# LSTM cell state in the four-layer residual stack: PSUM copies for the tanh, SBUF copies for the recurrence

A Trainium2 kernel in raw Bass, reviewed for correctness before it was run.

## The reference

~~~python
import numpy as np
import jax
import jax.numpy as jnp
def _softmax(x, axis=-1):
    return jax.nn.softmax(x, axis=axis)
def _gelu(x):
    return jax.nn.gelu(x, approximate=True)
def _silu(x):
    return jax.nn.silu(x)
def _sigmoid(x):
    return jax.nn.sigmoid(x)
def _layernorm(x, axis=-1, eps=1e-05):
    m = jnp.mean(x, axis=axis, keepdims=True)
    v = jnp.var(x, axis=axis, keepdims=True)
    return (x - m) / jnp.sqrt(v + eps)
def _scatter_add(tgt, idx, src, axis=0):
    return tgt.at[idx].add(src)
def _segment_sum(src, seg, n):
    return jax.ops.segment_sum(src, seg, n)
kernel_name = 'mk_cond_resid_d4_seqx_r2_8e0f27'
def setup_inputs(seed: int=0):
    np.random.seed(seed)
    _w = jnp.asarray
    def _rec_inputs():
        import jax
        import jax.numpy as jnp
        _rk = jax.random.key(seed)
        x = -7.109e-05 + 0.9999 * jax.random.normal(jax.random.fold_in(_rk, 1), (4, 1024, 512), jnp.float32)
        _lenS = 1024 - jax.random.randint(jax.random.fold_in(_rk, 7), (4,), 0, max(1, 1024 // 4) + 1, jnp.int32)
        _lenS2 = 1024 - jax.random.randint(jax.random.fold_in(_rk, 8), (4,), 0, max(1, 1024 // 4) + 1, jnp.int32)
        cond_1024 = 0.00191187 + 0.999416 * jax.random.normal(jax.random.fold_in(_rk, 11), (4, 512), jnp.float32)
        return (x, cond_1024)
    x, cond_1024 = _rec_inputs()
    def _L0_cond_setup():
        import jax, jax.numpy as jnp
        import numpy as np
        N, T, D, H = (128, 128, 512, 512)
        key = jax.random.key(seed)
        k1, k2, k3, k4 = jax.random.split(key, 4)
        x = jax.random.normal(k1, (N, T, D), dtype=jnp.float32)
        h0 = jax.random.normal(k2, (N, H), dtype=jnp.float32)
        Wx = jax.random.normal(k3, (D, H), dtype=jnp.float32) / jnp.sqrt(jnp.float32(D))
        Wh = jax.random.normal(k4, (H, H), dtype=jnp.float32) / jnp.sqrt(jnp.float32(H))
        b = jnp.zeros((H,), dtype=jnp.float32)
        return {'x': x, 'h0': h0, 'Wx': Wx, 'Wh': Wh, 'b': b}
    _L0_cond_all = _L0_cond_setup()
    _L0_cond_in = {k: v for k, v in _L0_cond_all.items() if k in ('Wx', 'Wh', 'b')}
    del _L0_cond_all
    def _L1_cond_setup():
        import jax, jax.numpy as jnp
        import numpy as np
        key = jax.random.key(seed)
        ks = jax.random.split(key, 8)
        B, L, D, N, K = (4, 2048, 512, 64, 4)
        return {'x': jax.random.normal(ks[0], (B, L, D), dtype=jnp.float32), 'conv_w': jax.random.normal(ks[1], (K, 1, D), dtype=jnp.float32) * 0.1, 'conv_b': jnp.zeros((D,), dtype=jnp.float32), 'Wp': jax.random.normal(ks[2], (D, 2 * N), dtype=jnp.float32) * (1.0 / np.sqrt(D)), 'bp': jnp.zeros((2 * N,), dtype=jnp.float32), 'Ws': jax.random.normal(ks[3], (D, N), dtype=jnp.float32) * (1.0 / np.sqrt(D)), 'bs': jnp.zeros((N,), dtype=jnp.float32), 'A_log': jax.random.normal(ks[4], (N,), dtype=jnp.float32) * 0.02, 'dt_log': jax.random.normal(ks[5], (N,), dtype=jnp.float32) * 0.02, 'Wo': jax.random.normal(ks[6], (N, D), dtype=jnp.float32) * (1.0 / np.sqrt(N)), 'bo': jnp.zeros((D,), dtype=jnp.float32)}
    _L1_cond_all = _L1_cond_setup()
    _L1_cond_in = {k: v for k, v in _L1_cond_all.items() if k in ('conv_b', 'Wp', 'bp', 'Ws', 'bs', 'A_log', 'dt_log', 'Wo', 'bo')}
    del _L1_cond_all
    def _L2_cond_setup():
        import jax, jax.numpy as jnp
        import numpy as np
        N, T, D, H = (64, 256, 512, 512)
        key = jax.random.key(seed)
        k1, k2, k3, k4 = jax.random.split(key, 4)
        x = jax.random.normal(k1, (N, T, D), dtype=jnp.float32)
        h0 = jax.random.normal(k2, (N, H), dtype=jnp.float32)
        Wx = jax.random.normal(k3, (D, 4 * H), dtype=jnp.float32) / np.sqrt(D)
        Wh = jax.random.normal(k4, (H, 4 * H), dtype=jnp.float32) / np.sqrt(H)
        b = jnp.zeros((4 * H,), dtype=jnp.float32)
        return {'x': x, 'h0': h0, 'Wx': Wx, 'Wh': Wh, 'b': b}
    _L2_cond_all = _L2_cond_setup()
    _L2_cond_in = {k: v for k, v in _L2_cond_all.items() if k in ('Wx', 'Wh', 'b')}
    del _L2_cond_all
    def _L3_cond_setup():
        import jax, jax.numpy as jnp
        import numpy as np
        B, T, D = (128, 32, 512)
        ADA, INTER, RANK = (512, 512, 8)
        LN_EPS = 1e-05
        def _layernorm(x, g, b):
            mu = jnp.mean(x, axis=-1, keepdims=True)
            var = jnp.var(x, axis=-1, keepdims=True)
            return (x - mu) * jax.lax.rsqrt(var + LN_EPS) * g + b
        key = jax.random.key(seed)
        ks = jax.random.split(key, 9)
        return {'x': jax.random.normal(ks[0], (B, T, D), dtype=jnp.float32), 'ada_emb': jax.random.normal(ks[1], (B, ADA), dtype=jnp.float32), 'base_layer': jax.random.normal(ks[2], (D, D), dtype=jnp.float32), 'w1': jax.random.normal(ks[3], (ADA, INTER), dtype=jnp.float32) * 0.02, 'b1': jnp.zeros((INTER,), dtype=jnp.float32), 'w2': jax.random.normal(ks[4], (INTER, 2 * D * RANK), dtype=jnp.float32) * 0.02, 'b2': jnp.zeros((2 * D * RANK,), dtype=jnp.float32), 'ln_g': jnp.ones((ADA,), dtype=jnp.float32), 'ln_b': jnp.zeros((ADA,), dtype=jnp.float32)}
    _L3_cond_all = _L3_cond_setup()
    _L3_cond_in = {k: v for k, v in _L3_cond_all.items() if k in ('base_layer', 'w1', 'b1', 'w2', 'b2', 'ln_g', 'ln_b')}
    del _L3_cond_all
    return {'x': x, 'cond_1024': cond_1024, 'L0_cond_Wx': _L0_cond_in['Wx'], 'L0_cond_Wh': _L0_cond_in['Wh'], 'L0_cond_b': _L0_cond_in['b'], 'L1_cond_conv_b': _L1_cond_in['conv_b'], 'L1_cond_Wp': _L1_cond_in['Wp'], 'L1_cond_bp': _L1_cond_in['bp'], 'L1_cond_Ws': _L1_cond_in['Ws'], 'L1_cond_bs': _L1_cond_in['bs'], 'L1_cond_A_log': _L1_cond_in['A_log'], 'L1_cond_dt_log': _L1_cond_in['dt_log'], 'L1_cond_Wo': _L1_cond_in['Wo'], 'L1_cond_bo': _L1_cond_in['bo'], 'L2_cond_Wx': _L2_cond_in['Wx'], 'L2_cond_Wh': _L2_cond_in['Wh'], 'L2_cond_b': _L2_cond_in['b'], 'L3_cond_base_layer': _L3_cond_in['base_layer'], 'L3_cond_w1': _L3_cond_in['w1'], 'L3_cond_b1': _L3_cond_in['b1'], 'L3_cond_w2': _L3_cond_in['w2'], 'L3_cond_b2': _L3_cond_in['b2'], 'L3_cond_ln_g': _L3_cond_in['ln_g'], 'L3_cond_ln_b': _L3_cond_in['ln_b']}
def reference(x, cond_1024, L0_cond_Wx, L0_cond_Wh, L0_cond_b, L1_cond_conv_b, L1_cond_Wp, L1_cond_bp, L1_cond_Ws, L1_cond_bs, L1_cond_A_log, L1_cond_dt_log, L1_cond_Wo, L1_cond_bo, L2_cond_Wx, L2_cond_Wh, L2_cond_b, L3_cond_base_layer, L3_cond_w1, L3_cond_b1, L3_cond_w2, L3_cond_b2, L3_cond_ln_g, L3_cond_ln_b):
    import jax
    import jax.numpy as jnp
    def _L0_cond_ref(x, h0, Wx, Wh, b):
        import jax, jax.numpy as jnp
        import numpy as np
        N, T, D, H = (128, 128, 512, 512)
        xW = jnp.einsum('ntd,dh->nth', x, Wx) + b
        def step(prev_h, xw_t):
            next_h = jnp.tanh(xw_t + prev_h @ Wh)
            return (next_h, next_h)
        _, hs = jax.lax.scan(step, h0, jnp.swapaxes(xW, 0, 1))
        return jnp.swapaxes(hs, 0, 1)
    def _L1_cond_ref(x, conv_w, conv_b, Wp, bp, Ws, bs, A_log, dt_log, Wo, bo):
        import jax, jax.numpy as jnp
        import numpy as np
        B, L, D = x.shape
        K = conv_w.shape[0]
        N = Ws.shape[1]
        x_pad = jnp.pad(x, ((0, 0), (K - 1, 0), (0, 0)))
        conv = conv_b + sum((x_pad[:, k:k + L, :] * conv_w[k, 0] for k in range(K)))
        proj = conv @ Wp + bp
        B_t = jax.nn.softplus(proj[..., :N])
        C_t = jnp.tanh(proj[..., N:])
        u = x @ Ws + bs
        A = -jax.nn.softplus(A_log)
        dt = jax.nn.softplus(dt_log)
        decay = 1.0 + dt * A
        def step(state, inputs):
            u_t, b_t, c_t = inputs
            state = decay * state + dt * b_t * u_t
            return (state, c_t * state)
        init = jnp.zeros((B, N), dtype=x.dtype)
        xs = tuple((jnp.swapaxes(a, 0, 1) for a in (u, B_t, C_t)))
        _, ys = jax.lax.scan(step, init, xs, unroll=4)
        y = jnp.swapaxes(ys, 0, 1)
        return y @ Wo + bo
    def _L2_cond_ref(x, h0, Wx, Wh, b):
        import jax, jax.numpy as jnp
        import numpy as np
        N, T, D, H = (64, 256, 512, 512)
        Hdim = h0.shape[1]
        xW = jnp.einsum('ntd,dg->ntg', x, Wx) + b
        c0 = jnp.zeros_like(h0)
        def step(carry, xw_t):
            prev_h, prev_c = carry
            A = xw_t + prev_h @ Wh
            i = jax.nn.sigmoid(A[:, 0:Hdim])
            f = jax.nn.sigmoid(A[:, Hdim:2 * Hdim])
            o = jax.nn.sigmoid(A[:, 2 * Hdim:3 * Hdim])
            g = jnp.tanh(A[:, 3 * Hdim:4 * Hdim])
            next_c = f * prev_c + i * g
            next_h = o * jnp.tanh(next_c)
            return ((next_h, next_c), next_h)
        _, hs = jax.lax.scan(step, (h0, c0), jnp.swapaxes(xW, 0, 1))
        return jnp.swapaxes(hs, 0, 1)
    def _L3_cond_ref(x, ada_emb, base_layer, w1, b1, w2, b2, ln_g, ln_b):
        import jax, jax.numpy as jnp
        import numpy as np
        B, T, D = (128, 32, 512)
        ADA, INTER, RANK = (512, 512, 8)
        LN_EPS = 1e-05
        def _layernorm(x, g, b):
            mu = jnp.mean(x, axis=-1, keepdims=True)
            var = jnp.var(x, axis=-1, keepdims=True)
            return (x - mu) * jax.lax.rsqrt(var + LN_EPS) * g + b
        b, t, d = x.shape
        ae = _layernorm(ada_emb, ln_g, ln_b)
        h = jax.nn.gelu(ae @ w1 + b1, approximate=False)
        xw = h @ w2 + b2
        x_a, x_b = jnp.split(xw, 2, axis=-1)
        x_a = x_a.reshape(b, d, RANK)
        x_b = x_b.reshape(b, d, RANK)
        layer = base_layer[None, :, :] + jnp.einsum('bdr,bkr->bdk', x_a, x_b)
        out = jnp.einsum('btc,bco->bto', x, layer)
        return x + out
    x = x + _L0_cond_ref(x, cond_1024, L0_cond_Wx, L0_cond_Wh, L0_cond_b)
    x = x + _L1_cond_ref(x, cond_1024[:, None, :], L1_cond_conv_b, L1_cond_Wp, L1_cond_bp, L1_cond_Ws, L1_cond_bs, L1_cond_A_log, L1_cond_dt_log, L1_cond_Wo, L1_cond_bo)
    x = x + _L2_cond_ref(x, cond_1024, L2_cond_Wx, L2_cond_Wh, L2_cond_b)
    x = x + _L3_cond_ref(x, cond_1024, L3_cond_base_layer, L3_cond_w1, L3_cond_b1, L3_cond_w2, L3_cond_b2, L3_cond_ln_g, L3_cond_ln_b)
    return x
_drawn_inputs = setup_inputs
def setup_inputs(seed=0):
    import zlib
    import numpy as np
    out = dict(_drawn_inputs(seed))
    spreads = {'L0_cond_b': (0.0, 0.1),
     'L1_cond_conv_b': (0.0, 0.1),
     'L1_cond_bp': (0.0, 0.1),
     'L1_cond_bs': (0.0, 0.1),
     'L1_cond_bo': (0.0, 0.1),
     'L2_cond_b': (0.0, 0.551),
     'L3_cond_b1': (0.0, 0.513),
     'L3_cond_b2': (0.0, 0.1),
     'L3_cond_ln_g': (1.0, 0.6),
     'L3_cond_ln_b': (0.0, 0.8)}
    factors = {'L1_cond_A_log': 7.019, 'L1_cond_dt_log': 4.992}
    for name, (base, spread) in spreads.items():
        noise = np.random.default_rng([zlib.crc32(name.encode()), seed]).standard_normal(out[name].shape)
        drawn = base * np.exp(spread * noise) if base else spread * noise
        out[name] = jnp.asarray(drawn.astype(out[name].dtype))
    for name, factor in factors.items():
        out[name] = (out[name] * factor).astype(out[name].dtype)
    return out
~~~

## The kernel before

This version passed the check below.

Parts that the change does not touch are left out, as marked.

~~~python
import numpy as np
import concourse.bass as bass
from concourse import mybir
from contextlib import ExitStack
F32 = mybir.dt.float32
F16 = mybir.dt.float16
U32 = mybir.dt.uint32
ALU = mybir.AluOpType
ACT = mybir.ActivationFunctionType
AX = mybir.AxisListType
RMAX = bass.bass_isa.ReduceOp.max
P = 128
NB, T, D = 4, 1024, 512
CT = 32
NCH = T // CT
TOK = NB * CT
KB = D // P
QC = 32
NQ = P // QC
G = 4
GB = G * KB
NS = 64
TAPS = 4
RANK = 8
LN_EPS = 1e-5
H_SCALE = 4096.0
R_SCALE = 8192.0
NH = 2
HB = KB // NH
HG = G * HB
HW = HG * QC
RW = KB * QC
LO = 16
XS = 2 * LO
PIECES = [(a, a + 4) for a in range(0, CT, 4)]
# ... lines 36 to 38 left out
WQ = W2C // NQ
DP = WQ // RANK
W2BUFS = 3
VROWS = 56
XT_STEP = 4
HALO_STEP = 14
OUT_STEPS = [5, 11, 28, 29]
OUT_FREE_STEP = 8
SSM_MMS = [("u", TAPS - 1, b) for b in range(KB)] + [(c, k, b) for c in "BC" for k in range(TAPS) for b in range(KB)]
SSM_CUTS = [0, 9, 18, 27, 36]
EXP_STEP = 2
SERIES_STEP = 3
CT_STEP = 5
L0_STEPS = [6, 7, 8, 10]
X1_STEP = 6
WO_STEP = 9
X2_STEP = 10
HOLD_STEPS = [30, 31]
HS = CT * NB // 2
HT = HS // 2
LOG1P = (1.9999999998028126, 0.66666679307440023, 0.39998690902876916, 0.28620722106320493, 0.21393250697162652, 0.24413067815745709)
ARRIVE_STEP = 20
L2_STEP = 12
W1_STEP = 1
GELU_STEP = 2
W2_STEPS = [5 + -(-5 * q // 4) for q in range(W2N)]
LMAX_STEP = 5
LMAX_W = 1024
LMAX_N = KB * G * D // LMAX_W
LSCALE_STEP = LMAX_STEP + LMAX_N
LSPLIT_STEP = LSCALE_STEP + 3
H0_STEPS = [LSPLIT_STEP + G * (k + 1) for k in range(KB)]
WPK_STEP = 3
CB_STEP = 9
SSM_PREP_STEP = CT - 1
LAYER_STEP = CT
FIRST_HOLD = 6
# ... lines 76 to 78 left out
FIRST_FULL, LAST_FULL = 4, NCH - 3
assert (LAST_FULL + 1 - FIRST_FULL) % 2 == 0
HEAD = list(range(0, FIRST_FULL))
TAIL = list(range(LAST_FULL + 1, NCH + 3))
def resid_stack_kernel(nc, x, cond, l0_Wx, l0_Wh, l0_b, conv_b, Wp, bp, Ws, bs, A_log, dt_log, Wo, bo,
                       l2_Wx, l2_Wh, l2_b, base, w1, b1, w2, b2, ln_g, ln_b, out):
    ctx = ExitStack()
    with ctx:
        def sb(name, shape, dt=F32):
            return ctx.enter_context(nc.sbuf_tensor(name, shape, dt))
        def pb(name):
            return ctx.enter_context(nc.psum_tensor(name, [P, 512], F32))
        def sem(name):
            return ctx.enter_context(nc.semaphore(name))
# ... lines 93 to 115 left out
        xscale_r = sb("rnn_in_scale", [P, 1])
        b_lsc = sb("b_lstm_scaled", [P, NH, G, HB])
        spt = sb("softplus_A_dt", [P, 2])
        decay = sb("decay", [P, CT])
# ... lines 120 to 129 left out
        def hidden(v):
            return v.rearrange("p (b t n) -> p b t n", b=KB, t=CT)
        HALO = TAPS - 1
        xrow = sb("x_rows", [P, D])
# ... lines 134 to 146 left out
        tr = [[sb(f"lstm_sums_{h}{e}", [P, HG, XS + NB]) for e in range(2)] for h in range(NH)]
        gate = [sb(f"lstm_gates_2c{h}", [P, G + 1, HB * NB]) for h in range(NH)]
        cell = [t[:, G, :] for t in gate]
        prod = [sb(f"lstm_ig_fc{h}", [P, 2, HB * NB]) for h in range(NH)]
        o_s = [sb(f"lstm_o_scaled{h}", [P, HB * NB]) for h in range(NH)]
        tc = [sb(f"lstm_tanh_c{h}", [P, HB * NB]) for h in range(NH)]
        zabs, zmax, ez, den, rden, sr, qr, bt, ct, drive, pol_a, pol_b, st_ = [
            stage[:, 3 * 512 + HS * q:3 * 512 + HS * (q + 1)] for q in range(13)]
        wpk = stage[:, 6 * 512:10 * 512].rearrange("p (k b c) -> p k b c", k=TAPS, b=KB)
        wo2 = stage[:, 10 * 512:11 * 512]
        y = stage[:, 11 * 512:11 * 512 + TOK].rearrange("p (t n) -> p t n", n=NB)
        states = st_.rearrange("p (t n) -> p t n", n=2)
        st0 = sb("state0", [P, 2])
        spw = sb("softplus_work", [P, 9, 2])
        whl32 = wxl
        xl_flat = [t[:, :, :, :].rearrange("p t g n -> p (t g n)") for t in xl]
        w1s = xl_flat[1].rearrange("p (k n) -> p k n", k=KB)
        w2s = [layer[:, q, :, :].rearrange("p k d -> p (k d)") for q in range(W2BUFS)]
        whr32 = layer[:, W2BUFS - 1, :, :]
        xw = xl_flat[0].rearrange("p (e r a d) -> p e r a d", e=2, r=RANK, d=DP)
        xab = sb("x_a", [RANK, NB, D])
        xbb = xl_flat[1][0:RANK, :].rearrange("p (n d) -> p n d", n=NB)
        baseI = layer[:, NB - 1, :, :]
        crow, lnc, lnq = [t[0:NB, :, :, :].rearrange("p b t n -> p (b t n)") for t in (x2, x2s[0], x3s[0])]
        stat = sb("ln_stat", [NB, 8])
        aeT = sb("aeT", [P, KB, QC])
        hmT = sb("hmT", [P, KB, QC])
        hm_arg = sb("hm_arg", [P, KB, QC])
        psL0, psL1, psR, psOut, psX, psS, psA, psB = [pb(n) for n in
            ("ps_lstm0", "ps_lstm1", "ps_rnn", "ps_out", "ps_x", "ps_ssm", "ps_lstm_in_a", "ps_lstm_in_b")]
        psL = (psL0, psL1)
        arg_r = psR[:, RW:RW + KB * NB].rearrange("p (g n) -> p g n", n=NB)
        arg = [psL0[:, HW + h * HG * NB:HW + (h + 1) * HG * NB].rearrange("p (g n) -> p g n", n=NB) for h in range(NH)]
        psI = (psA, psB)
        d_rnnw, d_rnnx, d_x0, d_rows, d_crow, d_lstmw, d_w1, d_wx, d_ssm, d_xab, d_base, d_b2 = [sem(n) for n in
            ("d_rnnw", "d_rnnx", "d_x0", "d_rows", "d_crow", "d_lstmw", "d_w1", "d_wx", "d_ssm", "d_xab", "d_base", "d_b2")]
        d_w2 = [sem(f"d_w2_{q}") for q in range(W2BUFS)]
        q_id, q_vec, q_cleared = [sem(n) for n in ("q_id", "vec_chain", "cleared")]
        (rows_mm, x0_mm, x0_t, xr0_mm, rmax, rmax_all, r_scaled, r_hi, r_split, rnn_h0_mm, ln_var, ln_std, ln_rows, ln_mm, ln_t,
         w1_mm, hm_t, hm_ready, w2_mm, xw_ready, lmax_s, lmax_all, l_scaled, l_src, l_hi, l_split, lstm_h0_mm, ab_exp,
         ssm_consts, layer_mm, layer_ready, wpk_ready, cb_mm, cb_ready, lmax_row, lmax_top) = [sem(n) for n in (
            "rows_mm", "x0_mm", "x0_ready", "xr0_mm", "rnn_max", "rnn_max_all", "rnn_scaled", "rnn_hi", "rnn_split", "rnn_h0_mm",
            "ln_var", "ln_std", "ln_rows", "ln_mm", "ln_ready", "w1_mm", "hm_arg_ready", "hm_ready", "w2_mm", "xw_ready", "lstm_max",
            "lstm_max_all", "lstm_scaled", "lstm_src", "lstm_hi", "lstm_split", "lstm_h0_mm", "ab_exp", "ssm_consts",
            "layer_mm", "layer_ready", "wpk_ready", "cb_mm", "cb_ready", "lstm_max_row", "lstm_max_top")]
        arrive = sem("engines_arrived")
        x_arrived = sem("x_arrived")
        go = {e: sem(f"go_{e}") for e in ("pe", "act", "vec", "pool")}
        names = [f"{n}{h}" for h in range(NH) for n in ("lstm_mm", "lstm_summed", "lstm_gated", "lstm_cell", "lstm_tanhc",
                                                        "lstm_h_ready", "lstm_in_ready")]
        names += ["rnn_mm", "rnn_x_filled", "rnn_summed", "rnn_tanh", "rnn_h_ready", "vec_done", "pool_done", "act_done",
                  "xT_mm", "xT_ready", "l0_mm", "l0_ready", "b_mm", "c_mm", "exp_ready", "ct_ready", "y_ready", "wo_mm",
                  "x2_ready", "l2_mm", "l2_ready", "out_mm", "out_ready", "out_stored", "x1_ready", "x3_ready", "next_x_arrived"]
        sets = [{n: sem(f"{n}_{e}") for n in names} for e in range(2)]
        set_range = []
        for e in range(2):
            nums = sorted(s.num for s in sets[e].values())
            assert nums == list(range(nums[0], nums[0] + len(nums)))
            set_range.append(range(nums[0], nums[-1] + 1))
        block = ctx.enter_context(nc.Block())
        def rows(w):
            return w.rearrange("(k p) n -> p k n", p=P)
        def pipeline(eng, body):
            for i in HEAD:
# ... lines 211 to 276 left out
        def _(pool):
# ... lines 278 to 286 left out
            def body(_i, par, known, w, p):
# ... lines 288 to 293 left out
                Q = nc.gpsimd
# ... lines 295 to 355 left out
        def _(act):
# ... lines 357 to 376 left out
            act.dma_start(xrow[:, :], x.rearrange("n (i t) d -> i n t d", t=CT)[1]).then_inc(x_arrived, 16)
            nc.scalar.activation(stat[:, 6:7], stat[:, 2:3], ACT.Tanh).then_inc(ln_std, 1)
            act.wait_ge(r_scaled, 1)
            for k in range(KB):
                nc.scalar.activation(whr[:, k, 0, :, :].rearrange("p j (b c) -> p j b c", b=KB),
                                     whr32[:, k, :].rearrange("p (b j c) -> p j b c", b=KB, c=QC),
                                     ACT.Identity, scale=wscale[:, 0:1]).then_inc(r_hi, 1)
            act.wait_ge(r_scaled, 2)
            for m in range(KB):
                act.wait_ge(xr0_mm, m // 2 + 1)
                nc.scalar.activation(xr[0][:, m, :, :], (psA, psB)[m // 2][:, TOK * m:TOK * (m + 1)].rearrange("p (t n) -> p t n", n=NB),
                                     ACT.Identity, bias=b_rsc[:, m:m + 1], scale=xscale_r[:, :]).then_inc(x0_t, 1)
            gate_scale = act.alloc_register("gate_scale")
            rnn_scale = act.alloc_register("rnn_scale")
            act.reg_load(rnn_scale, unscale[0:1, 0:1].bitcast(U32))
            A = nc.scalar
            def body(_i, par, known, w, p):
                S, S_last = sets[par], sets[1 - par]
                def hidden_layer():
                    act.wait_ge(hm_t, 1)
                    for m in range(KB):
                        A.activation(hmT[:, m, 0:NB], hm_arg[:, m, 0:NB], ACT.Gelu, bias=b1T[:, m:m + 1]).then_inc(hm_ready, 1)
                def low_rank_rows(g):
                    act.wait_ge(w2_mm, KB * (g + 1))
                    A.activation(xw[:, g // (W2G // 2), :, g % (W2G // 2), :],
                                 (psB, psOut)[g % 2][:, 0:WQ].rearrange("p (d r) -> p r d", r=RANK), ACT.Copy).then_inc(xw_ready, 1)
                def lstm_weights(u):
                    k, g = u // G, u % G
                    src = whl32[:, k, g * D:(g + 1) * D]
                    if u == 0:
                        act.wait_ge(l_scaled, 1)
                    A.activation(src, src, ACT.Identity, scale=lgate[:, g // (G - 1):g // (G - 1) + 1]).then_inc(l_src, 1)
                    act.wait_ge(l_src, u + 1)
                    for h in range(NH):
                        A.activation(whl[:, k, h, 0, :, g * HB * QC:(g + 1) * HB * QC].rearrange("p j (b c) -> p j b c", b=HB),
                                     src.rearrange("p (h b j c) -> p h j b c", h=NH, b=HB, j=NQ)[:, h], ACT.Copy).then_inc(l_hi, 1)
                def gates(h, s):
                    act.wait_ge(S[f"lstm_summed{h}"], s + 1)
                    A.activation(gate[h][:, 0:G, :].rearrange("p g q -> p (g q)"), psL0[:, HW + h * HG * NB:HW + (h + 1) * HG * NB],
                                 ACT.Tanh, scale=gate_scale).then_inc(S[f"lstm_gated{h}"], 1)
                def out_gate(h, s):
                    act.wait_ge(S[f"lstm_gated{h}"], s + 1)
                    A.activation(o_s[h][:, :], gate[h][:, 2, :], ACT.Copy, scale=H_SCALE, bias=H_SCALE)
                def tanh_cell(h, s):
                    act.wait_ge(S[f"lstm_cell{h}"], s + 1)
                    A.activation(tc[h][:, :], cell[h], ACT.Tanh, scale=0.5).then_inc(S[f"lstm_tanhc{h}"], 1)
                for s in range(CT):
                    if w["lstm"]:
                        gates(0, s)
                        out_gate(0, s)
                        gates(1, s)
                        tanh_cell(0, s)
                        out_gate(1, s)
                        tanh_cell(1, s)
                    if s == 0 and p["rnn"]:
                        act.wait_ge(S_last["x1_ready"], len(PIECES))
                    if w["rnn"]:
                        act.wait_ge(S["rnn_summed"], s + 1)
                        A.activation(hr[:, :, s, :], arg_r, ACT.Tanh, scale=rnn_scale).then_inc(S["rnn_tanh"], 1)
                    if s == ARRIVE_STEP:
                        act.sem_inc(arrive, 1)
                    if known == 0:
                        if s == GELU_STEP:
                            hidden_layer()
                        if s in W2_STEPS and W2_STEPS.index(s) % KB == KB - 1:
                            low_rank_rows(W2_STEPS.index(s) // KB)
                        if LSPLIT_STEP <= s < LSPLIT_STEP + KB * G:
                            lstm_weights(s - LSPLIT_STEP)
                        if WPK_STEP <= s < WPK_STEP + TAPS * KB // 2:
                            if s == WPK_STEP:
                                act.wait_ge(d_ssm, 16 * 4)
                            for u in range(2 * (s - WPK_STEP), 2 * (s - WPK_STEP + 1)):
                                k, b = u // KB, u % KB
                                A.activation(wpk[:, k, b, :], wp[:, b, :], ACT.Copy, scale=condT[:, b, k:k + 1]).then_inc(wpk_ready, 1)
                        if s == SSM_PREP_STEP - 1:
                            A.activation(spw[:, 0, :], ab, ACT.Abs).then_inc(ab_exp, 1)
                            act.wait_ge(ab_exp, 1)
                            A.activation(spw[:, 1, :], spw[:, 0, :], ACT.Exp, scale=-1.0).then_inc(ab_exp, 1)
                            act.reg_load(gate_scale, unscale[0:1, 1:2].bitcast(U32))
                    if w["l0"]:
# ... lines 457 to 461 left out
                        if s - 1 in L0_STEPS:
                            m = L0_STEPS.index(s - 1)
                            act.wait_ge(S["l0_mm"], m + 1)
                            A.activation(xr[1 - par][:, m, :, :],
                                         (psA, psX if known == 0 else psB)[m % 2][:, TOK * m:TOK * (m + 1)].rearrange("p (t n) -> p t n", n=NB),
                                         ACT.Identity, bias=b_rsc[:, m:m + 1], scale=xscale_r[:, :]).then_inc(S["l0_ready"], 1)
                    if w["mid"]:
                        if s == EXP_STEP:
                            act.wait_ge(S["b_mm"], 1)
                            A.activation(zabs, psS[:, 0:HS], ACT.Abs, bias=b_BC[:, 0:1]).then_inc(S["act_done"], 1)
                            act.wait_ge(S["act_done"], 1)
                            A.activation(ez, zabs, ACT.Exp, scale=-1.0).then_inc(S["exp_ready"], 1)
                        if s == EXP_STEP + 1:
                            A.activation(zmax, psS[:, 0:HS], ACT.Relu, bias=b_BC[:, 0:1]).then_inc(S["exp_ready"], 1)
                        if s == CT_STEP:
                            act.wait_ge(S["c_mm"], 1)
                            A.activation(ct, psB[:, 0:HS], ACT.Tanh, bias=b_BC[:, 1:2]).then_inc(S["ct_ready"], 1)
                        if X2_STEP <= s < X2_STEP + 2:
                            act.wait_ge(S["wo_mm"], 1)
# ... lines 481 to 483 left out
                        if s == X2_STEP + 2:
                            act.wait_ge(S["x2_ready"], KB)
                            if p["lstm"]:
                                act.wait_ge(S_last["x3_ready"], len(PIECES))
                            A.activation(x2s[1 - par], x2[:, :, :, :], ACT.Copy, scale=2 * H_SCALE)
                        if L2_STEP < s <= L2_STEP + GB:
# ... lines 490 to 493 left out
                            A.activation(xl[1 - par][:, :, h * HG + g * HB + hb, :],
                                         psI[b % 2][:, TOK * b:TOK * (b + 1)].rearrange("p (t n) -> p t n", n=NB), ACT.Identity,
                                         bias=b_lsc[:, h, g, hb:hb + 1],
                                         scale=xscale[:, g // (G - 1):g // (G - 1) + 1]).then_inc(S["l2_ready"], 1)
                    if p["out"] and s == OUT_FREE_STEP:
                        act.wait_ge(S_last["out_stored"], 16 * NB)
                    if w["out"] and s == OUT_STEPS[-1] + 1:
                        act.wait_ge(S["out_mm"], 1)
                        A.activation(orow[:, :], psOut[:, :], ACT.Copy, scale=0.5 / H_SCALE).then_inc(S["out_ready"], 1)
                next_chunk(act, "act")
            pipeline(act, body)
        @block.vector
        def _(vec):
# ... lines 507 to 512 left out
            V = nc.vector
            CLEAR = [hrs[:, :, :], hls[:, :, :], cell[0], cell[1], st0[:, :], x1T[0][:, :, :, :], psL0[:, :], psL1[:, :], psR[:, :],
# ... lines 515 to 524 left out
            prep(V.reduce_sum(stat[:, 4:5], lnq[:, :], axis=AX.X))
            V.tensor_scalar(stat[:, 2:3], stat[:, 4:5], 1.0 / D, LN_EPS, ALU.mult, ALU.add).then_inc(ln_var, 1)
            vec.wait_ge(d_rnnw, 16)
            V.tensor_reduce(wmax[:, 0:1], whr32.rearrange("p k n -> p (k n)"), AX.X, ALU.max, apply_absolute_value=True).then_inc(rmax, 1)
# ... lines 529 to 556 left out
            for k in range(KB):
                V.tensor_scalar(aeT[:, k, 0:NB], psS[:, 64 + NB * k:64 + NB * (k + 1)], ln_gT[:, k:k + 1], ln_bT[:, k:k + 1],
                                ALU.mult, ALU.add).then_inc(ln_t, 1)
            def prepare(r):
                if r == W1_STEP:
                    vec.wait_ge(w1_mm, 1)
                    V.transpose(hm_arg[:, :, :], psB[:, 0:RW].rearrange("p (g c) -> p g c", c=QC)).then_inc(hm_t, 1)
                if LMAX_STEP <= r < LMAX_STEP + LMAX_N:
                    u = r - LMAX_STEP
# ... lines 566 to 571 left out
                if r == LSCALE_STEP:
                    vec.wait_ge(lmax_row, 1)
                    V.tensor_reduce(wmaxa[0:1, 1:2], psL1[0:1, 0:P], AX.X, ALU.max).then_inc(lmax_top, 1)
                if r == LSCALE_STEP + 1:
                    vec.wait_ge(lmax_all, 1)
# ... lines 577 to 597 left out
                if r == CB_STEP + 1:
                    vec.wait_ge(cb_mm, 1)
                    V.tensor_tensor(b_BC[:, :], nvec[:, 0:2], psL0[:, 0:2], ALU.add).then_inc(cb_ready, 1)
                if SSM_PREP_STEP <= r < SSM_PREP_STEP + 4:
                    a_exp, a_max, a_den, a_s, a_q, a_0, a_1 = [spw[:, q, :] for q in range(1, 8)]
                    if r == SSM_PREP_STEP:
                        vec.wait_ge(ab_exp, 2)
                        prep(V.tensor_scalar(a_max, ab, 0.0, None, ALU.max), wait=False)
                        prep(V.tensor_scalar(a_den, a_exp, 2.0, None, ALU.add))
                        prep(V.reciprocal(a_den, a_den))
                    if r == SSM_PREP_STEP + 1:
                        prep(V.tensor_tensor(a_s, a_exp, a_den, ALU.mult))
                        prep(V.tensor_tensor(a_q, a_s, a_s, ALU.mult))
                        prep(V.tensor_scalar(a_0, a_q, LOG1P[5], None, ALU.mult))
                        prep(V.scalar_tensor_tensor(out=a_1, in0=a_0, scalar=LOG1P[4], in1=a_q, op0=ALU.add, op1=ALU.mult))
                    if r == SSM_PREP_STEP + 2:
                        prep(V.scalar_tensor_tensor(out=a_0, in0=a_1, scalar=LOG1P[3], in1=a_q, op0=ALU.add, op1=ALU.mult))
                        prep(V.scalar_tensor_tensor(out=a_1, in0=a_0, scalar=LOG1P[2], in1=a_q, op0=ALU.add, op1=ALU.mult))
                        prep(V.scalar_tensor_tensor(out=a_0, in0=a_1, scalar=LOG1P[1], in1=a_q, op0=ALU.add, op1=ALU.mult))
                        prep(V.scalar_tensor_tensor(out=a_1, in0=a_0, scalar=LOG1P[0], in1=a_s, op0=ALU.add, op1=ALU.mult))
                    if r == SSM_PREP_STEP + 3:
                        prep(V.tensor_tensor(spt[:, :], a_1, a_max, ALU.add))
                        prep(V.tensor_tensor(decay1[:, :], spt[:, 0:1], spt[:, 1:2], ALU.mult))
                        prep(V.tensor_scalar(decay1[:, :], decay1[:, :], -1.0, 1.0, ALU.mult, ALU.add))
                        prep(V.memset(decay[:, :], 1.0))
                        V.tensor_scalar(decay[:, :], decay[:, :], decay1[:, :], None, ALU.mult).then_inc(ssm_consts, 1)
                if r == LAYER_STEP:
                    vec.wait_ge(d_base, 16)
                    vec.wait_ge(q_id, 2)
                    for b in range(KB):
                        d = baseI[:, b, P * b:P * (b + 1)]
                        prep(V.scalar_tensor_tensor(out=d, in0=ident[:, :], scalar=2.0, in1=d, op0=ALU.mult, op1=ALU.add), wait=(b == KB - 1))
                if r > LAYER_STEP and (r - LAYER_STEP) % 2 == 1:
                    u = (r - LAYER_STEP) // 2
                    vec.wait_ge(layer_mm, u + 1)
                    V.tensor_tensor(layer[:, u // KB, u % KB, :], psOut[:, :], baseI[:, u % KB, :], ALU.add
                                    ).then_inc(layer_ready, 1)
            def body(_i, par, known, w, p):
                S, S_last = sets[par], sets[1 - par]
                n = [0]
                def mark(ins):
                    n[0] += 1
                    ins.then_inc(S["vec_done"], 1)
                    return n[0]
                def half(t, h):
                    return t[:, h * HB:(h + 1) * HB]
                def transpose(h, s):
                    if known == 2 and s == 0:
                        vec.wait_ge(lstm_h0_mm, KB)
                    if s == 0:
                        vec.wait_ge(S[f"lstm_in_ready{h}"], 1)
                    vec.wait_ge(S[f"lstm_mm{h}"], s + 1)
                    return mark(V.transpose(tr[h][s % 2][:, :, 0:QC], psL[h][:, 0:HW].rearrange("p (g c) -> p g c", c=QC)))
                def reduce(h, s, at):
                    vec.wait_ge(S["vec_done"], at)
                    three = tr[h][s % 2][:, :, :].rearrange("p g (s n) -> p g s n", n=NB)[:, :, 0:XS // NB + 1:LO // NB, :]
                    V.tensor_reduce(arg[h], three.rearrange("p g s n -> p g n s"), AX.X, ALU.add
                                    ).then_inc(S[f"lstm_summed{h}"], 1)
                def products(h, s):
                    vec.wait_ge(S[f"lstm_gated{h}"], s + 1)
                    return mark(V.scalar_tensor_tensor(out=prod[h][:, :, :], in0=gate[h][:, 0:2, :], scalar=1.0,
                                                       in1=gate[h][:, G - 1:G + 1, :], op0=ALU.add, op1=ALU.mult))
                def new_cell(h, at):
                    vec.wait_ge(S["vec_done"], at)
                    V.scalar_tensor_tensor(out=cell[h], in0=prod[h][:, 1, :], scalar=0.5, in1=prod[h][:, 0, :],
                                           op0=ALU.mult, op1=ALU.add).then_inc(S[f"lstm_cell{h}"], 1)
                def next_x_filled(h, s):
                    if s + 1 < CT:
                        vec.wait_ge(S[f"lstm_in_ready{h}"], s + 2)
                def tanh_done(h, s):
                    vec.wait_ge(S[f"lstm_tanhc{h}"], s + 1)
                o3 = [t[:, :].rearrange("p (b n) -> p b n", b=HB) for t in o_s]
                t3 = [t[:, :].rearrange("p (b n) -> p b n", b=HB) for t in tc]
                def h_part(h, s):
                    return mark(V.tensor_tensor(half(hl, h)[:, :, s, :], o3[h], t3[h], ALU.mult))
                def hi_part(h):
                    return mark(V.tensor_tensor(half(hls, h)[:, :, 0:NB], o3[h], t3[h], ALU.mult))
                def lo_part(h, s, at):
                    vec.wait_ge(S["vec_done"], at)
                    V.tensor_tensor(half(hls, h)[:, :, LO:LO + NB], half(hl, h)[:, :, s, :], half(hls, h)[:, :, 0:NB], ALU.subtract
                                    ).then_inc(S[f"lstm_h_ready{h}"], 1)
                def ssm_stage(s, part):
                    if s == SERIES_STEP and part == 0:
                        vec.wait_ge(S["exp_ready"], 1)
                        m_den[0] = mark(V.tensor_scalar(den, ez, 2.0, None, ALU.add))
                    if s == SERIES_STEP and part == 2:
                        vec.wait_ge(S["vec_done"], m_den[0])
                        mark(V.reciprocal(rden[:, 0:HT], den[:, 0:HT]))
                    if s == SERIES_STEP + 1 and part == 0:
                        m_den[0] = mark(V.reciprocal(rden[:, HT:HS], den[:, HT:HS]))
                    if s == SERIES_STEP + 1 and part == 2:
                        vec.wait_ge(S["vec_done"], m_den[0])
                        at = mark(V.tensor_tensor(sr, ez, rden, ALU.mult))
                        vec.wait_ge(S["vec_done"], at)
                        m_q[0] = mark(V.tensor_tensor(qr, sr, sr, ALU.mult))
                    if s == SERIES_STEP + 2 and part == 0:
                        vec.wait_ge(S["vec_done"], m_q[0])
                        m_p[0] = mark(V.tensor_scalar(pol_a, qr, LOG1P[5], None, ALU.mult))
                    if s == SERIES_STEP + 2 and part == 2:
                        series(pol_b, pol_a, LOG1P[4], qr)
# ... lines 698 to 703 left out
                    if s == SERIES_STEP + 4 and part == 0:
                        vec.wait_ge(S["exp_ready"], 2)
                        vec.wait_ge(S["vec_done"], m_p[0])
                        m_p[0] = mark(V.tensor_tensor(bt, pol_b, zmax, ALU.add))
                    if s == SERIES_STEP + 4 and part == 2:
                        vec.wait_ge(S["vec_done"], m_p[0])
                        at = mark(V.scalar_tensor_tensor(out=drive, in0=psS[:, HS:2 * HS], scalar=b_u, in1=bt, op0=ALU.add, op1=ALU.mult))
                        vec.wait_ge(S["vec_done"], at)
                        scan(0)
                    if s == SERIES_STEP + 5 and part == 0:
                        m_p[0] = scan(1)
                    if s == SERIES_STEP + 5 and part == 2:
                        vec.wait_ge(S["vec_done"], m_p[0])
                        vec.wait_ge(S["ct_ready"], 1)
                        mark(V.tensor_copy(st0[:, :], states[:, CT - 1, :]))
                        if known == 1:
                            vec.wait_ge(q_id, 3)
# ... lines 721 to 725 left out
                def series(out_, in_, c, x_):
                    vec.wait_ge(S["vec_done"], m_p[0])
                    m_p[0] = mark(V.scalar_tensor_tensor(out=out_, in0=in_, scalar=c, in1=x_, op0=ALU.add, op1=ALU.mult))
                def scan(j):
                    dv = drive.rearrange("p (t n) -> p t n", n=2)
                    return mark(V.tensor_tensor_scan(states[:, :, j], decay[:, :], dv[:, :, j], st0[:, j:j + 1], ALU.mult, ALU.add))
                m_den, m_q, m_p = [0], [0], [0]
                def transpose_rnn(s):
# ... lines 734 to 736 left out
                    vec.wait_ge(S["rnn_mm"], s + 1)
                    return mark(V.transpose(tr_r[s % 2][:, :, 0:QC], psR[:, 0:RW].rearrange("p (g c) -> p g c", c=QC)))
                def reduce_rnn(s, at):
                    vec.wait_ge(S["vec_done"], at)
                    three = tr_r[s % 2][:, :, :].rearrange("p g (s n) -> p g s n", n=NB)[:, :, 0:XS // NB + 1:LO // NB, :]
                    V.tensor_reduce(arg_r, three.rearrange("p g s n -> p g n s"), AX.X, ALU.add).then_inc(S["rnn_summed"], 1)
                for s in range(CT):
                    if s == ARRIVE_STEP:
                        vec.sem_inc(arrive, 1)
                    if w["mid"] and not w["lstm"]:
                        ssm_stage(s, 0)
                    if w["lstm"]:
                        at = transpose(0, s)
                        reduce(0, s, at)
                        at = transpose(1, s)
                        p_at = products(0, s)
                        reduce(1, s, at)
                        new_cell(0, p_at)
                        if w["rnn"]:
                            r_at = transpose_rnn(s)
                        p_at = products(1, s)
                        tanh_done(0, s)
                        h_part(0, s)
                        next_x_filled(0, s)
                        at = hi_part(0)
                        new_cell(1, p_at)
                        lo_part(0, s, at)
                        if w["mid"]:
                            ssm_stage(s, 0)
                        tanh_done(1, s)
                        hi_part(1)
                        next_x_filled(1, s)
                        at = h_part(1, s)
                        if w["rnn"]:
                            reduce_rnn(s, r_at)
                        lo_part(1, s, at)
                    elif w["rnn"]:
                        r_at = transpose_rnn(s)
                        reduce_rnn(s, r_at)
                    if w["mid"]:
                        ssm_stage(s, 2)
                    if w["rnn"]:
                        vec.wait_ge(S["rnn_tanh"], s + 1)
                        at = mark(V.tensor_scalar(hrs[:, :, 0:NB], hr[:, :, s, :], R_SCALE, None, ALU.mult))
                        vec.wait_ge(S["vec_done"], at)
                        V.scalar_tensor_tensor(out=hrs[:, :, LO:LO + NB], in0=hr[:, :, s, :], scalar=R_SCALE, in1=hrs[:, :, 0:NB],
                                               op0=ALU.mult, op1=ALU.subtract).then_inc(S["rnn_h_ready"], 1)
                    if known in (0, 1):
                        prepare(CT * known + s)
                next_chunk(vec, "vec")
            pipeline(vec, body)
        @block.tensor
        def _(pe):
            mm = nc.tensor.matmul
            def hold(n, bank=psS):
                for _ in range(n):
                    mm(bank[:, 3 * TOK:4 * TOK], ident[:, :], ident[:, :], start=True, stop=True)
            pe.wait_ge(q_id, 2)
            hold(FIRST_HOLD, psOut)
            pe.wait_ge(d_x0, 16)
            for b in range(KB):
                last = x_transpose(mm, xrow, psX, ident, b)
            last.then_inc(x0_mm, 1)
            pe.wait_ge(d_rows, 16 * 12)
            mm(psS[:, 0:VROWS], vrow[:, :], ident[0:VROWS, 0:VROWS], start=True, stop=True).then_inc(rows_mm, 1)
            for h in range(2):
                mm(psS[NS * h:NS * (h + 1), VROWS:VROWS + 5], nrow[:, :], ident[0:5, 0:5], start=True, stop=True,
                   tile_position=(0, NS * h)).then_inc(rows_mm, 1)
            hold(FIRST_HOLD, psOut)
            pe.wait_ge(x0_t, 1)
            pe.wait_ge(d_rnnx, 16)
            for m in range(KB):
                for k in range(KB):
                    last = rnn_in(mm, wxr, xT[0], (psA, psB)[m // 2], m, k)
                if m % 2 == 1:
                    last.then_inc(xr0_mm, 1)
            pe.wait_ge(ln_rows, 1)
# ... lines 814 to 816 left out
            def light(r):
                s = r % CT
                if r < CT:
                    return (r > 0 and s not in (XT_STEP, CB_STEP) and r not in W2_STEPS and r not in H0_STEPS
                            and s not in L0_STEPS)
                return s == X2_STEP + 1
            def prepare(r):
                if r == W1_STEP:
# ... lines 825 to 827 left out
                    for k in range(KB):
                        for j in range(NQ):
                            last = mm(psB[QC * j:QC * (j + 1), 0:RW], aeT[:, k, :], w1s[:, k, :].rearrange("p (b j c) -> p j b c", j=NQ, c=QC)[:, j],
                                      start=(k == 0), stop=(k == KB - 1), tile_position=(0, QC * j))
                    last.then_inc(w1_mm, 1)
# ... lines 833 to 858 left out
                if r == LSCALE_STEP:
                    pe.wait_ge(lmax_s, 1)
                    mm(psL1[0:1, 0:P], wmax[:, 1:2], ident[:, :], start=True, stop=True).then_inc(lmax_row, 1)
                if r == LSCALE_STEP + 1:
                    pe.wait_ge(lmax_top, 1)
                    mm(psL1[:, P:P + 1], ident[0:1, 0:1].to_broadcast([1, P]), wmaxa[0:1, 1:2], start=True, stop=True).then_inc(lmax_all, 1)
                if r in H0_STEPS:
                    k = H0_STEPS.index(r)
# ... lines 867 to 885 left out
            def body(_i, par, known, w, p):
                S, S_last = sets[par], sets[1 - par]
                for s in range(CT):
# ... lines 889 to 961 left out
                    if w["mid"] and s < len(SSM_CUTS) - 1:
# ... lines 963 to 968 left out
                        for q in range(SSM_CUTS[s], SSM_CUTS[s + 1]):
# ... lines 970 to 972 left out
                            for h in range(2):
                                o_ = dict(u=psS[NS * h:NS * (h + 1), HS:2 * HS], B=psS[NS * h:NS * (h + 1), 0:HS],
                                          C=psB[NS * h:NS * (h + 1), 0:HS])[c]
# ... lines 976 to 1033 left out
N_CLEAR = 13
_INS = ['x', 'cond_1024', 'L0_cond_Wx', 'L0_cond_Wh', 'L0_cond_b', 'L1_cond_conv_b', 'L1_cond_Wp', 'L1_cond_bp',
# ... lines 1036 to 1038 left out
def kernel(**inputs):
# ... lines 1040 to 1043 left out
    for name in _INS:
        a = np.ascontiguousarray(inputs[name])
        arrays[f"in_{name}"] = a
        args.append(nc.dram_tensor(f"in_{name}", a.shape, mybir.dt.from_np(a.dtype), kind="ExternalInput").ap())
    out = nc.dram_tensor("out_0", (NB, T, D), F32, kind="ExternalOutput").ap()
# ... lines 1049 to 1052 left out
~~~

## The change

The tanh of the new LSTM cell state sits on the critical path of every step, and ScalarE is closer to PSUM than to SBUF. The change therefore has VectorE write the new cell into spare PSUM columns, `cell_p`, and ScalarE takes its tanh from there. The copy that the next step needs in `gate[h][:, G, :]` is recomputed from the same products at the end of the step by `keep_cell`, off the critical path. A wait at the end of the chunk closes the last copy before the semaphore set changes.

~~~diff
--- before.py
+++ after.py
@@ -177,8 +177,9 @@
         psL = (psL0, psL1)
         arg_r = psR[:, RW:RW + KB * NB].rearrange("p (g n) -> p g n", n=NB)
         arg = [psL0[:, HW + h * HG * NB:HW + (h + 1) * HG * NB].rearrange("p (g n) -> p g n", n=NB) for h in range(NH)]
         psI = (psA, psB)
+        cell_p = [psL1[:, HW:HW + HB * NB], psR[:, RW + KB * NB:RW + KB * NB + HB * NB]]
         d_rnnw, d_rnnx, d_x0, d_rows, d_crow, d_lstmw, d_w1, d_wx, d_ssm, d_xab, d_base, d_b2 = [sem(n) for n in
             ("d_rnnw", "d_rnnx", "d_x0", "d_rows", "d_crow", "d_lstmw", "d_w1", "d_wx", "d_ssm", "d_xab", "d_base", "d_b2")]
         d_w2 = [sem(f"d_w2_{q}") for q in range(W2BUFS)]
         q_id, q_vec, q_cleared = [sem(n) for n in ("q_id", "vec_chain", "cleared")]
@@ -418,9 +419,9 @@
                     act.wait_ge(S[f"lstm_gated{h}"], s + 1)
                     A.activation(o_s[h][:, :], gate[h][:, 2, :], ACT.Copy, scale=H_SCALE, bias=H_SCALE)
                 def tanh_cell(h, s):
                     act.wait_ge(S[f"lstm_cell{h}"], s + 1)
-                    A.activation(tc[h][:, :], cell[h], ACT.Tanh, scale=0.5).then_inc(S[f"lstm_tanhc{h}"], 1)
+                    A.activation(tc[h][:, :], cell_p[h], ACT.Tanh, scale=0.5).then_inc(S[f"lstm_tanhc{h}"], 1)
                 for s in range(CT):
                     if w["lstm"]:
                         gates(0, s)
                         out_gate(0, s)
@@ -658,10 +659,13 @@
                     return mark(V.scalar_tensor_tensor(out=prod[h][:, :, :], in0=gate[h][:, 0:2, :], scalar=1.0,
                                                        in1=gate[h][:, G - 1:G + 1, :], op0=ALU.add, op1=ALU.mult))
                 def new_cell(h, at):
                     vec.wait_ge(S["vec_done"], at)
-                    V.scalar_tensor_tensor(out=cell[h], in0=prod[h][:, 1, :], scalar=0.5, in1=prod[h][:, 0, :],
+                    V.scalar_tensor_tensor(out=cell_p[h], in0=prod[h][:, 1, :], scalar=0.5, in1=prod[h][:, 0, :],
                                            op0=ALU.mult, op1=ALU.add).then_inc(S[f"lstm_cell{h}"], 1)
+                def keep_cell(h):
+                    return mark(V.scalar_tensor_tensor(out=cell[h], in0=prod[h][:, 1, :], scalar=0.5, in1=prod[h][:, 0, :],
+                                                       op0=ALU.mult, op1=ALU.add))
                 def next_x_filled(h, s):
                     if s + 1 < CT:
                         vec.wait_ge(S[f"lstm_in_ready{h}"], s + 2)
                 def tanh_done(h, s):
@@ -769,8 +773,10 @@
                         at = h_part(1, s)
                         if w["rnn"]:
                             reduce_rnn(s, r_at)
                         lo_part(1, s, at)
+                        keep_cell(0)
+                        kept_at = keep_cell(1)
                     elif w["rnn"]:
                         r_at = transpose_rnn(s)
                         reduce_rnn(s, r_at)
                     if w["mid"]:
@@ -782,8 +788,10 @@
                         V.scalar_tensor_tensor(out=hrs[:, :, LO:LO + NB], in0=hr[:, :, s, :], scalar=R_SCALE, in1=hrs[:, :, 0:NB],
                                                op0=ALU.mult, op1=ALU.subtract).then_inc(S["rnn_h_ready"], 1)
                     if known in (0, 1):
                         prepare(CT * known + s)
+                if w["lstm"]:
+                    vec.wait_ge(S["vec_done"], kept_at)
                 next_chunk(vec, "vec")
             pipeline(vec, body)
         @block.tensor
         def _(pe):
~~~

## The check

The check is the build for the chip, then a run in the instruction-level simulator with its race detector on. The run must end, and the outputs must be finite and agree with the reference within bounds. The ways it can end:

A. it passes
B. a data race: two accesses to the same memory (SBUF, PSUM or DRAM) that nothing orders, a PSUM bank conflict among them
C. a semaphore race: a wait that different increments can meet, or an increment or clear that is not ordered with a wait and can change what the wait sees
D. deadlock or hang: instructions wait on each other for ever, whether the build finds the cycle, the simulator stops, or the run times out
E. NaN or inf turns up in an output or on the way
F. wrong values: finite, but they differ from the reference by more than the check allows
G. a read of memory that was never written or still holds another tile's data, or an access out of bounds
H. the build refuses the kernel: no space, an operand or instruction that the hardware rules do not allow, or a check of the builder such as low-precision accumulation
I. the chip stops the program with an error

## The review, before the run

**Placement.** HB\*NB = 8, HW = 256 and RW = 128. `cell_p[0]` is psL1 columns 256–263, beside the LSTM sums in 0–255. `cell_p[1]` is psR columns 144–151, after `arg_r` in 128–143. Nothing overlaps by address. The Trainium skill's page "PSUM — Partial Sum Buffer" says a collision goes by bank and quadrant, so the question is who else is in psL1 and psR at that moment.

**psL1.**
- `new_cell(0, s)` follows `transpose(1, s)` in VectorE order, and that waits `lstm_mm1 >= s + 1`. TensorE's writes for step s are complete.
- ScalarE reads after `lstm_cell0`. Meanwhile VectorE touches only psR (`transpose_rnn`) and SBUF until `tanh_done(0, s)`.
- TensorE's writes for step s+1 use `hls`. The earliest release is `lstm_h_ready0` from `lo_part(0, s, at)`, which comes after `tanh_done(0, s)`. Starting both banks on half 0's blocks is still late enough.
- The maximum search and the h0 products use psL0 and psL1 in `known` 0 and 1. The LSTM starts at `known == 2`.

**psR.**
- With the RNN active, `transpose_rnn(s)` waits `rnn_mm >= s + 1` and precedes `new_cell(1, s)`.
- ScalarE's previous read of psR was the RNN tanh of step s-1. VectorE waited for it with `vec.wait_ge(S["rnn_tanh"], s + 1)`.
- `reduce_rnn` writes psR only after `tanh_done(1, s)`, so it cannot meet ScalarE's read of `cell_p[1]`.
- The next RNN matmuls need `rnn_h_ready`, issued later still. In the tail without the RNN, the visible code shows no other writer of psR.

**Written bits and stale data.** A starting matmul clears bits and leaves data alone. Each PSUM cell is written after its bank's group ends and read before the next group begins. `arg` and `arg_r` already live this way.

**SBUF cell, RAW.** The old code got completion of `cell[h]` through `lstm_tanhc`; that no longer covers it.
- `keep_cell` is marked on `vec_done`.
- In step s+1, `transpose(0)` takes a later mark and `reduce(0, s, at)` waits for it, before `products(0)`. Only VectorE increments this counter, in order, so reaching that count needs both copies complete.
- Across a chunk the counter changes set. `vec.wait_ge(S["vec_done"], kept_at)` completes the last copies on the old set before that; for the cell itself `reduce(0, 0, at)` in the next chunk also waits for a mark later than both copies.

**SBUF cell, WAR.** `products(h, s)` read the old cell, and `new_cell` waited for its mark. ScalarE's `gates` writes rows 0–3 of `gate[h]` only; the cell is row 4. ScalarE no longer reads row 4.

**prod.** `prod[0]` and `prod[1]` are each rewritten only by `products` of the next step, after both copies. `keep_cell` needs no wait of its own, because `new_cell` already waited for the same products.

**Semaphores.** `vec_done` gains 2 per step, 64 per chunk. LSTM and RNN steps go from 10 to 12 marks, so 320 becomes 384 plus the SSM marks. Every wait uses a value returned by `mark`, so none is left with an old number. The last increments are waited for before `next_chunk`, hence before VectorE's `arrive` in the next chunk. A later clear of the old set stays ordered. `lstm_cell` still gets one increment per step.

**Deadlock.** `keep_cell` adds no wait, and the end wait counts only instructions already issued. `kept_at` is set wherever `w["lstm"]` holds.

**Rules and numerics.** The output is fp32 in PSUM and both tensor inputs are in SBUF, so the PSUM write-width and one-PSUM-input rules hold. Shapes are [128, 8] throughout. Both copies use the same fp32 operation on the same operands. The first step still reads `cell` from `CLEAR`.

**Least trust.** The elided TensorE body deserves the least trust. A clock-keeping `hold` aimed at psL1 or psR during LSTM steps would collide. Its default bank is psS, the calls shown use psOut, and the recurrent sums already occupy these two banks.

Chances: A 90%, B 5%, C 1%, D 1%, E 0.5%, F 1%, G 0.5%, H 0.5%, I 0.5%.

Forecast: A.

## The result

The version passed the check. It also gave the right result on a Trainium2 chip.

## An earlier try

An earlier version of this change failed with a semaphore race:

~~~text
SemaphoreRace: SP (I-314) clears semaphore 220:vec_done_1 from 320 to 0 but is not ordered after these increments of it, which may then land after it:
  DVE (I-17158) (incremented it to 319)
  DVE (I-17159) (incremented it to 320)
~~~

From that version to this one:

~~~diff
--- before.py
+++ after.py
@@ -657,20 +657,20 @@
                 def products(h, s):
                     vec.wait_ge(S[f"lstm_gated{h}"], s + 1)
                     return mark(V.scalar_tensor_tensor(out=prod[h][:, :, :], in0=gate[h][:, 0:2, :], scalar=1.0,
                                                        in1=gate[h][:, G - 1:G + 1, :], op0=ALU.add, op1=ALU.mult))
                 def new_cell(h, at):
                     vec.wait_ge(S["vec_done"], at)
                     V.scalar_tensor_tensor(out=cell_p[h], in0=prod[h][:, 1, :], scalar=0.5, in1=prod[h][:, 0, :],
                                            op0=ALU.mult, op1=ALU.add).then_inc(S[f"lstm_cell{h}"], 1)
                 def keep_cell(h):
-                    mark(V.scalar_tensor_tensor(out=cell[h], in0=prod[h][:, 1, :], scalar=0.5, in1=prod[h][:, 0, :],
-                                                op0=ALU.mult, op1=ALU.add))
+                    return mark(V.scalar_tensor_tensor(out=cell[h], in0=prod[h][:, 1, :], scalar=0.5, in1=prod[h][:, 0, :],
+                                                       op0=ALU.mult, op1=ALU.add))
                 def next_x_filled(h, s):
                     if s + 1 < CT:
                         vec.wait_ge(S[f"lstm_in_ready{h}"], s + 2)
                 def tanh_done(h, s):
                     vec.wait_ge(S[f"lstm_tanhc{h}"], s + 1)
                 o3 = [t[:, :].rearrange("p (b n) -> p b n", b=HB) for t in o_s]
                 t3 = [t[:, :].rearrange("p (b n) -> p b n", b=HB) for t in tc]
                 def h_part(h, s):
                     return mark(V.tensor_tensor(half(hl, h)[:, :, s, :], o3[h], t3[h], ALU.mult))
@@ -769,32 +769,34 @@
                             ssm_stage(s, 0)
                         tanh_done(1, s)
                         hi_part(1)
                         next_x_filled(1, s)
                         at = h_part(1, s)
                         if w["rnn"]:
                             reduce_rnn(s, r_at)
                         lo_part(1, s, at)
                         keep_cell(0)
-                        keep_cell(1)
+                        kept_at = keep_cell(1)
                     elif w["rnn"]:
                         r_at = transpose_rnn(s)
                         reduce_rnn(s, r_at)
                     if w["mid"]:
                         ssm_stage(s, 2)
                     if w["rnn"]:
                         vec.wait_ge(S["rnn_tanh"], s + 1)
                         at = mark(V.tensor_scalar(hrs[:, :, 0:NB], hr[:, :, s, :], R_SCALE, None, ALU.mult))
                         vec.wait_ge(S["vec_done"], at)
                         V.scalar_tensor_tensor(out=hrs[:, :, LO:LO + NB], in0=hr[:, :, s, :], scalar=R_SCALE, in1=hrs[:, :, 0:NB],
                                                op0=ALU.mult, op1=ALU.subtract).then_inc(S["rnn_h_ready"], 1)
                     if known in (0, 1):
                         prepare(CT * known + s)
+                if w["lstm"]:
+                    vec.wait_ge(S["vec_done"], kept_at)
                 next_chunk(vec, "vec")
             pipeline(vec, body)
         @block.tensor
         def _(pe):
             mm = nc.tensor.matmul
             def hold(n, bank=psS):
                 for _ in range(n):
                     mm(bank[:, 3 * TOK:4 * TOK], ident[:, :], ident[:, :], start=True, stop=True)
             pe.wait_ge(q_id, 2)
~~~

## Which parts matter

Each of these was run through the same check:

- the change without its part at lines 422 to 422 (from `A.activation(tc[h][:, :], cell[h], ACT.Tanh, scale=0.5).then_inc(S[f"l`) of the kernel before: gave wrong values ("output 0 (4, 1024, 512): relative error 1.394e-01 (under 2e-2 is asked for); farthest at (1, 495, 13): 8.695362091064453 for -26.202695846557617")
- the change without its part at lines 786 to 786 (from `next_chunk(vec, "vec")`) of the kernel before: failed with a semaphore race ("SemaphoreRace: SP (I-314) clears semaphore 220:vec_done_1 from 320 to 0 but is not ordered after these increments of it, which may then land after it: /   DVE (I-17158) (incremented it to 319) /   DVE (I-17159) (incremented it to 320)")

## Why

**The SBUF copy across a chunk.** This is the place an earlier try decides. `keep_cell(0)` and `keep_cell(1)` come after `lo_part(1, s, at)`, whose `vec.wait_ge(S["vec_done"], at)` was the last wait on that counter in an LSTM step without RNN or SSM work.

An LSTM-only step has eight marks without the copies: two transposes, two `products`, two `h_part` and two `hi_part`. With the copies it has ten, and 32 steps give 320. Adding the RNN makes 12 per step, and the SSM adds more, so 320 marks an LSTM-only chunk. Increments 319 and 320 are the copies at s = 31.

The earlier try had no wait after them. The tool said that SP "clears semaphore 220:vec_done_1 from 320 to 0 but is not ordered after these increments of it". The change without its part at line 786 gave the same report. With `vec.wait_ge(S["vec_done"], kept_at)` before `next_chunk(vec, "vec")`, the run passes.

When the RNN runs, the wait on `at` before the second write of `hrs` already covers the copies, because its mark comes later on the same engine. That fits a report that names an LSTM-only chunk.

**The operand of the tanh.** `lstm_cell{h}` is now raised by the write to `cell_p[h]`, so `tanh_cell` must read `cell_p[h]`. Reading `cell[h]` there gave wrong values, with relative error 1.394e-01.

By the code, that read is ordered but one step old: `keep_cell` follows `tanh_done` in VectorE's order. This fits a numerical failure with no race.

**The SBUF copy inside a chunk.** In the next step, the call `reduce(0, s, at)` waits for the mark of `transpose(0, s)`, which is later than both copies. It therefore orders them before `products(0, s)` reads `cell[0]` and rewrites `prod[0]`. The same wait protects half 1. `keep_cell` needs no wait of its own, since `new_cell` has already waited for the products.

**psL1 columns 256–263.** `transpose(1, s)` waits for `lstm_mm1` before `new_cell(0, p_at)` writes. VectorE waits in `tanh_done(0, s)` before `lo_part(0, s, at)` raises `lstm_h_ready0`, the earliest release of the next recurrent matmuls.

Putting `cell_p[0]` in psL0 would be a small slip. `reduce(1, s, at)` has just released `gates(1, s)`, which reads psL0, and nothing would hold `new_cell(0)` back from that bank. Not run.

**psR columns 144–151.** With the RNN active, `transpose_rnn(s)` waits for `rnn_mm` before `new_cell(1, p_at)` writes. `reduce_rnn(s, r_at)` writes psR only after `tanh_done(1, s)`. Moving `reduce_rnn` to between `new_cell(1, p_at)` and `tanh_done(1, s)` would let VectorE write psR while ScalarE may be reading `cell_p[1]` there. Not run.

**Numerics.** `new_cell` and `keep_cell` apply the same fp32 operation to the same operands, so the tanh and the recurrence use the same cell.

**Not settled.** Much of the TensorE body and the clearing code is left out. The absence of another writer to these banks rests on the pass, not on lines that can be read. No timing is shown, so whether the shorter path gains anything is open.

## On a chip

A right result on a Trainium2 chip is reported, so correctness there has direct evidence, though nothing shown says how many runs it covers. The Trainium skill's page "PSUM — Partial Sum Buffer" says that two engines in one bank and quadrant at once raise an error and can corrupt data, so the orderings on psL1 and psR carry the risk under other timing. Any speed gain rests on nothing shown.

## The review in hindsight

The review was right: it saw what the old `lstm_tanhc` wait had covered ("that no longer covers it"), and the deciding step was to have the last increments waited for before `next_chunk`, so that the later clear of the old set stays ordered. For the cell's data, `reduce(0, s, at)` orders the copies inside a chunk and, at step 0 of the next one, across a chunk; `kept_at` orders their increments before the clear. The earlier try and the run without the end wait show that the end wait is needed, for the clear of the semaphore.

One thing was thinner than it could be. The count "320 becomes 384" is right for LSTM and RNN steps, but there the wait on `at` in the RNN block already covers the copies. The case that needs the new wait is the LSTM-only chunk, where eight marks become ten and the total is 320. Counting that case would have shown why the line is indispensable.

The doubt about `hold` in the left-out TensorE lines was a fair place for the least trust. The passing run did not bear it out.

## What to carry to other kernels

When a counted instruction is added after the last wait on its counter, check that a wait or an explicit drain still covers its increment before the semaphore is cleared, and check every loop variant. Here the LSTM-only chunk lacked that cover in the earlier try. When a signal moves to a new buffer, move each reader released by that signal too: a reader left on the old buffer can be fully ordered and still read a value one step old. When placing a value in spare PSUM columns, check the whole bank and quadrant, not the addresses alone.
